# A change to a kernel

A Trainium2 kernel in Tile for eight cores. Each change is traced through the code before it is run; then its result is given, and at the end why.

## The inputs

From the reference program:

~~~python
kernel_name = 'mk_adaln_d1_jaxref_r4_1ace7e'
~~~

The reference program's inputs, by name, type and shape, before any split over the cores:

~~~text
L0_attn_hidden_states: bfloat16 [4, 512, 1024]
L0_attn_in_proj_w: bfloat16 [1024, 4096]
L0_attn_conv_w: bfloat16 [2048, 4]
L0_attn_conv_b: bfloat16 [2048]
L0_attn_x_proj_w: bfloat16 [96, 2048]
L0_attn_dt_proj_w: bfloat16 [2048, 64]
L0_attn_dt_bias: bfloat16 [2048]
L0_attn_A_log: bfloat16 [2048, 16]
L0_attn_D_param: bfloat16 [2048]
L0_attn_out_proj_w: bfloat16 [1024, 2048]
L0_attn_dt_ln_w: bfloat16 [64]
L0_attn_B_ln_w: bfloat16 [16]
L0_attn_C_ln_w: bfloat16 [16]
L0_ffn_W_res: bfloat16 [16, 1024]
L0_ffn_W_pre: bfloat16 [4, 1024]
L0_ffn_W_post: bfloat16 [4, 1024]
L0_ffn_H_res_base: bfloat16 [4, 4]
L0_ffn_H_pre_base: bfloat16 [4]
L0_ffn_H_post_base: bfloat16 [4]
L0_ffn_gate: bfloat16 [1]
L0_ffn_W_branch: bfloat16 [256, 256]
L0_c: bfloat16 [4, 1024]
L0_wmod: bfloat16 [1024, 6144]
~~~

## The kernel

This version passes the check below. Parts that the changes do not touch are left out, as marked.

~~~python
import concourse.bass as bass
import concourse.tile as tile
from concourse import mybir
from concourse.libnrt import PhysicalAddress, get_dma_mask_from_physical, logical_to_physical_core_id
from concourse.masks import make_identity
F32 = mybir.dt.float32
BF = mybir.dt.bfloat16
A = mybir.AluOpType
AF = mybir.ActivationFunctionType
AX = mybir.AxisListType
ET = mybir.EngineType
GROUPS = [list(range(8))]
P = 128
L = 512
NT = 4
H = 1024
KH = 8
ND = 8
N = 16
R = 64
NA = 6
def input_shard_spec():
# ... lines 23 to 34 left out
def _phys(arm, logical):
    return logical_to_physical_core_id(logical, arm.node_id_4, trn_type="TRN2")
def kernel(tc, ins, outs):
    nc = tc.nc
    with tc.manual_schedule(engines={ET.PE, ET.Activation, ET.DVE, ET.Pool, ET.SP}):
        _body(tc, nc, ins, outs[0])
def _body(tc, nc, ins, out):
    x_d = ins["L0_attn_hidden_states"]
    def pool(name, **kw):
        return tc.sbuf_pool(name=name, bufs=1, **kw)
    with pool("const") as cp, tc.psum_pool(name="psum", bufs=1) as pp:
        xc = cp.tile([P, ND, L], BF, name="xc")
        sz = cp.tile([P, ND, L], BF, name="sz")
        woT = cp.tile([P, 16, H], BF, name="woT")
        yA = cp.tile([P, 2, NA, 256], BF, name="yA")
        yB = cp.tile([P, 2, ND - NA, 256], BF, name="yB")
        ysA = cp.tile([P, 2, NA, 256], BF, name="ysA")
        ysB = cp.tile([P, 2, ND - NA, 256], BF, name="ysB")
        modT = cp.tile([P, 8, 6], F32, name="modT")
        mods = cp.tile([P, 8, 6], F32, name="mods")
        AT = cp.tile([P, ND, N], F32, name="AT")
        w24T = cp.tile([P, KH, 24], BF, name="w24T")
        w24m = cp.tile([P, KH, 24], BF, name="w24m")
        wb = cp.tile([P, 2, 256], BF, name="wb")
        xtl = cp.tile([P, 2, H], BF, name="xtl")
        base = cp.tile([P, 24], F32, name="base")
        b24 = cp.tile([P, 24], F32, name="b24")
        gcol = cp.tile([P, 2], F32, name="gcol")
        Ddiag = cp.tile([P, ND, P], BF, name="Ddiag")
        gaD = cp.tile([P, KH, P], BF, name="gaD")
        hT = cp.tile([P, KH, L], BF, name="hT")
        wzB = cp.tile([P, KH, 512], BF, name="wzB")
        dpT = cp.tile([R, ND * P], BF, name="dpT")
        snT = cp.tile([R, L], BF, name="snT")
        bcT = cp.tile([32, L], BF, name="bcT")
        sn = cp.tile([P, NT, 96], BF, name="sn")
        cols = cp.tile([P, 24], F32, name="cols")
        cb1b = cp.tile([P, H], BF, name="cb1b")
        sbb = cp.tile([P, H], BF, name="sbb")
        gbb = cp.tile([P, H], BF, name="gbb")
        ident = cp.tile([P, P], BF, name="ident")
        mhalf = cp.tile([P, 8], F32, name="mhalf")
        def psmm(shape, dtype=F32):
            return pp.tile(shape, dtype, name="mm", tag="mm", bufs=3)
        def rsqrt(ap_, n):
            nc.gpsimd.tensor_tensor(out=ap_, in0=ap_, in1=mhalf[:, 0:n], op=A.pow)
        with pool("phase_a") as ap:
            x_sb = ap.tile([P, NT, H], BF, name="x_sb")
            c_sb = ap.tile([4, H], BF, name="c_sb")
            wmod = ap.tile([P, KH, 768], BF, name="wmod")
            wx = ap.tile([P, KH, 1024], BF, name="wx")
            wzA = ap.tile([P, KH, 512], BF, name="wzA")
            cw = ap.tile([P, ND, 4], BF, name="cw")
            rows = ap.tile([24, P], BF, name="rows")
            alog = ap.tile([P, ND, N], BF, name="alog")
            xpw = ap.tile([96, 1024], BF, name="xpw")
            dpw = ap.tile([P, ND, R], BF, name="dpw")
            lnw = ap.tile([P, 96], BF, name="lnw")
            w24 = ap.tile([24, H], BF, name="w24")
            bs = ap.tile([P, 25], BF, name="bs")
            xv = x_d[:, :, :].rearrange("b (t p) h -> p (b t) h", p=P)
            wmv = ins["L0_wmod"][:, :].rearrange("(k p) c -> p k c", p=P)
            wv = ins["L0_attn_in_proj_w"][:, :].rearrange("(k p) c -> p k c", p=P)
            mod_cc = tc.collective(replica_groups=GROUPS, shared_outs=[modT[:]], sems=1)
            cc = mod_cc.__enter__()
            nc.sync.dma_start(out=c_sb[:], in_=ins["L0_c"][:, :])
            nc.sync.dma_start(out=wmod[:, 0:4], in_=wmv[:, 0:4])
            nc.sync.dma_start(out=wmod[:, 4:8], in_=wmv[:, 4:8])
            nc.sync.dma_start(out=x_sb[:, 0:2, :], in_=xv[:, 0:2, :])
            nc.sync.dma_start(out=x_sb[:, 2:4, :], in_=xv[:, 2:4, :])
            pid = nc.sync.partition_id()
            half = nc.sync.snap(pid & 1)
            hc = nc.sync.snap(half * 1024)
            ht = nc.sync.snap(half * 256)
            make_identity(nc, ident[:])
            nc.gpsimd.memset(mhalf[:], -0.5)
            nc.gpsimd.dma_start(out=alog[:], in_=ins["L0_attn_A_log"][:, :].rearrange("(i p) n -> p i n", p=P))
            nc.gpsimd.dma_start(out=bs[:, 24:25], in_=ins["L0_ffn_gate"][:].partition_broadcast(P))
            nc.gpsimd.dma_start(out=cw[:], in_=ins["L0_attn_conv_w"][:, :].rearrange("(i p) k -> p i k", p=P))
            for q, key in enumerate(("L0_attn_conv_b", "L0_attn_dt_bias", "L0_attn_D_param")):
                nc.gpsimd.dma_start(out=rows[q * 8 : q * 8 + 8, :], in_=ins[key][:].rearrange("(i p) -> i p", p=P))
            for k in (0, 2):
                nc.sync.dma_start(out=wx[:, k : k + 2, :], in_=wv[:, k : k + 2, bass.ds(hc, 1024)])
            cps = psmm([P, KH, 4], BF)
            for k in range(KH):
                nc.tensor.transpose(cps[:, k, :], c_sb[:, k * P : (k + 1) * P], ident[0:4, 0:4])
            sc32 = ap.tile([P, KH, 4], F32, name="sc32")
            sc = ap.tile([P, KH, 2, 4], BF, name="sc")
            nc.scalar.activation(out=sc32[:], in_=cps[:], func=AF.Silu)
            nc.vector.tensor_copy(out=sc[:, :, 0, :], in_=sc32[:])
            nc.vector.tensor_sub(out=sc[:, :, 1, :], in0=sc32[:], in1=sc[:, :, 0, :])
            nc.scalar.activation(out=AT[:], in_=alog[:], func=AF.Exp)
            nc.scalar.activation(out=gcol[:, 0:1], in_=bs[:, 24:25], func=AF.Exp, scale=-1.0)
            mps = psmm([P, 6, 2, 4])
            for j in range(6):
                for k in range(KH):
                    nc.tensor.matmul(
                        mps[:, j].rearrange("p a b -> p (a b)"), wmod[:, k, j * P : (j + 1) * P],
                        sc[:, k].rearrange("p a b -> p (a b)"), start=(k == 0), stop=(k == KH - 1),
                    )
            mlo = ap.tile([P, 6, 4], F32, name="mlo")
            mhi = ap.tile([P, 6, 4], F32, name="mhi")
            nc.vector.tensor_copy(out=mlo[:], in_=mps[:, :, 1, :])
            nc.vector.tensor_add(out=mhi[:], in0=mps[:, :, 0, :], in1=mlo[:])
            nc.vector.tensor_copy(
                out=mods[:].rearrange("p (b two) j -> p b two j", two=2),
                in_=mhi[:].rearrange("p j b -> p b j").unsqueeze(2).to_broadcast([P, 4, 2, 6]),
            )
            (rs,) = cc.sems
            inc = cc.remote_dma_broadcast_einops(modT[:], mods[:], remote_sem=rs, rearrange="R p S f -> S p R f")
            cc.wait_inc(rs, inc, acquire=[modT[:]])
            mod_cc.__exit__(None, None, None)
            gate_d = nc.dram_tensor("mods_copy", [P, 48], F32)
            nc.sync.dma_start(out=gate_d[:, :], in_=mods[:].rearrange("p r j -> p (r j)"))
            for k in (4, 6):
                nc.sync.dma_start(out=wx[:, k : k + 2, :], in_=wv[:, k : k + 2, bass.ds(hc, 1024)])
            nc.sync.dma_start(out=xpw[:], in_=ins["L0_attn_x_proj_w"][:, :])
            nc.sync.dma_start(out=dpw[:], in_=ins["L0_attn_dt_proj_w"][:, :].rearrange("(i p) r -> p i r", p=P))
            for key, lo, n in (("L0_attn_dt_ln_w", 0, 64), ("L0_attn_B_ln_w", 64, 16), ("L0_attn_C_ln_w", 80, 16)):
                nc.sync.dma_start(out=lnw[:, lo : lo + n], in_=ins[key][:].partition_broadcast(P))
            nc.sync.dma_start(out=wzA[:], in_=wv[:, :, bass.ds(hc + 2048, 512)])
            nc.sync.dma_start(out=w24[0:16, :], in_=ins["L0_ffn_W_res"][:, :])
            nc.sync.dma_start(out=w24[16:20, :], in_=ins["L0_ffn_W_pre"][:, :])
            nc.sync.dma_start(out=w24[20:24, :], in_=ins["L0_ffn_W_post"][:, :])
            nc.sync.dma_start(out=wzB[:], in_=wv[:, :, bass.ds(hc + 2560, 512)])
            mv = modT[:].rearrange("p r j -> p (r j)")
            sa = mv[:, 0:8]
            ca1 = cp.tile([P, 8], F32, name="ca1")
            cb1 = cp.tile([P, 8], F32, name="cb1")
            xh = ap.tile([P, NT, H], BF, name="xh")
            agg = ap.tile([P, NT, 2], F32, name="agg")
            rst = ap.tile([P, NT], F32, name="rst")
            for t in range(NT - 1):
                st = ap.tile([P, 2, 6], F32, name="st", bufs=2)
# ... lines 169 to 171 left out
            asum = ap.tile([P, 3], F32, name="asum")
# ... lines 173 to 179 left out
            xpad = ap.tile([P, ND, L + 3], BF, name="xpad")
            nc.gpsimd.memset(xpad[:, :, 0:3], 0.0)
            nmr = ap.tile([P, NT], F32, name="nmr")
            nc.vector.tensor_mul(out=nmr[:], in0=agg[:, :, 0], in1=rst[:])
            nc.vector.tensor_scalar(out=nmr[:], in0=nmr[:], scalar1=-1.0, scalar2=None, op0=A.mult)
            for t in (0, 1, 2, 3):
                if t < 3:
                    nc.vector.tensor_scalar(out=xh[:, t, :], in0=x_sb[:, t, :], scalar1=agg[:, t, 0:1], scalar2=rst[:, t : t + 1], op0=A.subtract, op1=A.mult)
                else:
                    nc.scalar.activation(out=xh[:, t, :], in_=x_sb[:, t, :], func=AF.Identity, scale=rst[:, t : t + 1], bias=nmr[:, t : t + 1])
            rp = psmm([P, 24], BF)
            nc.tensor.transpose(rp[:], rows[:], ident[0:24, 0:24])
            nc.vector.tensor_copy(out=cols[:], in_=rp[:])
            cwf = ap.tile([P, ND, 4], F32, name="cwf")
            nc.vector.tensor_copy(out=cwf[:], in_=cw[:])
            c7 = ap.tile([P, 4, P], BF, name="c7")
            for k in range(4):
                nc.vector.tensor_scalar(out=c7[:, k, :], in0=ident[:], scalar1=cwf[:, 7, k : k + 1], scalar2=None, op0=A.mult)
            nc.vector.tensor_scalar(out=ca1[:], in0=mv[:, 8:16], scalar1=1.0, scalar2=None, op0=A.add)
            for k in range(KH):
                tp = psmm([P, L], BF)
                for t in range(NT):
                    nc.tensor.transpose(tp[:, t * P : (t + 1) * P], xh[:, t, k * P : (k + 1) * P], ident[:])
                if k % 2 == 0 or k == 7:
                    nc.vector.tensor_scalar(out=hT[:, k, :], in0=tp[:], scalar1=ca1[:, k : k + 1], scalar2=sa[:, k : k + 1], op0=A.mult, op1=A.add)
                else:
                    nc.scalar.activation(out=hT[:, k, :], in_=tp[:], func=AF.Identity, scale=ca1[:, k : k + 1], bias=sa[:, k : k + 1])
            nc.gpsimd.tensor_scalar(out=AT[:], in0=AT[:], scalar1=-1.0, scalar2=None, op0=A.mult)
            for i in range(ND):
                nc.gpsimd.tensor_tensor(out=Ddiag[:, i, :], in0=ident[:], in1=cols[:, 16 + i : 17 + i].to_broadcast([P, P]), op=A.mult)
            xpT = ap.tile([P, ND, 96], BF, name="xpT")
            sps = pp.tile([P, NT, 96], F32, name="yps", tag="yps", bufs=1)
            def xproj(i):
                for t in range(NT):
                    nc.tensor.matmul(sps[:, t, :], xc[:, i, t * P : (t + 1) * P], xpT[:, i, :], start=(i == 0 and t == 0), stop=(i == ND - 1 and t == NT - 1))
            def silu_x(i, src):
                nc.scalar.activation(out=xc[:, i, :], in_=src[:], func=AF.Silu, bias=cols[:, i : i + 1])
            def zproj_mm(i, ks=range(KH), ps=None):
                w = wzA if i < 4 else wzB
                o = (i % 4) * P
                if ps is None:
                    ps = psmm([P, L])
                for k in ks:
                    nc.tensor.matmul(ps[:], w[:, k, o : o + P], hT[:, k, :], start=(k == 0), stop=(k == KH - 1))
                return ps
            def zproj(i):
                ps = zproj_mm(i)
                nc.scalar.activation(out=sz[:, i, :], in_=ps[:], func=AF.Silu)
            accs = {}
            for i in range(ND):
# ... lines 230 to 233 left out
                if i < ND - 1:
                    acc = ap.tile([P, L], F32, name="acc", bufs=2)
# ... lines 236 to 242 left out
                if i == 0:
                    tp = psmm([P, ND, 96], BF)
                    for j in range(ND):
                        nc.tensor.transpose(tp[:, j, :], xpw[:, j * P : (j + 1) * P], ident[0:96, 0:96])
                    nc.scalar.copy(out=xpT[:], in_=tp[:])
                if i == 2:
                    tp = psmm([P, ND * P], BF)
                    for j in range(ND):
                        nc.tensor.transpose(tp[0:R, j * P : (j + 1) * P], dpw[:, j, :], ident[:])
                    nc.scalar.copy(out=dpT[:], in_=tp[0:R, :])
                if i == 6:
                    tp = psmm([P, KH, 24], BF)
                    for k in range(KH):
                        nc.tensor.transpose(tp[:, k, :], w24[:, k * P : (k + 1) * P], ident[0:24, 0:24])
                    nc.scalar.copy(out=w24T[:], in_=tp[:])
                if i >= 2:
                    xproj(i - 2)
# ... lines 260 to 265 left out
            smine = ap.tile([P, NT, 96], F32, name="smine")
            sother = ap.tile([P, NT, 96], F32, name="sother")
            nc.vector.tensor_copy(out=smine[:], in_=sps[:])
            with tc.collective(replica_groups=GROUPS, shared_outs=[sother[:]], sems=1, alternate_barrier_sems=True) as cc:
                (rs,) = cc.sems
                for arm in tc.SwitchCoreId([ET.Pool], n=128):
                    me = arm.logical
                    dst = PhysicalAddress.from_phys(_phys(arm, me ^ 1))
                    cc.remote_dma(
                        sother[:], smine[:], remote_sem=rs, pid=dst.pnc, routing_id=dst.rid,
                        dma_engine_mask=get_dma_mask_from_physical(arm.pa.phys, _phys(arm, me ^ 1)),
                    )
                cc.wait_inc(rs, 16, acquire=[sother[:]])
            for i in range(4):
                zproj(i)
            nc.vector.tensor_scalar(out=cb1[:], in0=mv[:, 32:40], scalar1=1.0, scalar2=None, op0=A.add)
            gg = cp.tile([P, 2, 8], F32, name="gg")
            gs = cp.tile([P, 2, 8], F32, name="gs")
            gab = mv.rearrange("p (s k) -> p s k", k=8)[:, 2::3, :]
            nc.vector.tensor_scalar(out=gs[:], in0=gab, scalar1=0.0, scalar2=None, op0=A.is_ge)
            nc.vector.tensor_scalar(out=gs[:], in0=gs[:], scalar1=2.0, scalar2=1.0, op0=A.mult, op1=A.subtract)
            nc.vector.tensor_mul(out=gg[:], in0=gab, in1=gs[:])
            nc.vector.tensor_scalar(out=gg[:], in0=gg[:], scalar1=0.25, scalar2=None, op0=A.max)
            nc.vector.tensor_mul(out=gg[:], in0=gg[:], in1=gs[:])
            for k in range(KH):
                nc.vector.tensor_scalar(out=gaD[:, k, :], in0=ident[:], scalar1=gg[:, 0, k : k + 1], scalar2=None, op0=A.mult)
            ssm = ap.tile([P, NT, 96], F32, name="ssm")
            ssq = ap.tile([P, NT, 96], F32, name="ssq")
            rr = ap.tile([P, NT], F32, name="rr")
            rr2 = ap.tile([P, NT, 2], F32, name="rr2")
# ... lines 296 to 315 left out
        with pool("phase_s", reuse_waits="tile") as sp:
            dt = sp.tile([P, ND, L], F32, name="dt")
            uT = sp.tile([P, ND, NT, P], BF, name="uT")
            Bd = sp.tile([P, N, NT, P], BF, name="Bd")
            Cb = sp.tile([P, N, L], BF, name="Cb")
            dAs = [sp.tile([P, 2, L], F32, name=f"dA{q}") for q in range(4)]
            def dtproj_mm(i):
                ps = psmm([P, L])
                nc.tensor.matmul(ps[:], dpT[:, i * P : (i + 1) * P], snT[:], start=True, stop=True)
                return ps
            def dtproj(i, ps=None):
                if ps is None:
                    ps = dtproj_mm(i)
                nc.scalar.activation(out=dt[:, i, :], in_=ps[:], func=AF.Softplus, bias=cols[:, 8 + i : 9 + i])
            def make_u(i, eng):
                u = sp.tile([P, L], BF, name="u", bufs=2)
                eng.tensor_tensor(out=u[:], in0=dt[:, i, :], in1=xc[:, i, :], op=A.mult)
                return u
            def make_uT(i, u, copy):
                tp = psmm([P, NT, P], BF)
                for t in range(NT):
                    nc.tensor.transpose(tp[:, t, :], u[:, t * P : (t + 1) * P], ident[:])
                copy(out=uT[:, i], in_=tp[:])
            def make_Bd(n, eng):
                eng.tensor_tensor(
                    out=Bd[:, n], in0=ident[:].unsqueeze(1).to_broadcast([P, NT, P]),
                    in1=sn[:, :, 64 + n : 65 + n].to_broadcast([P, NT, P]), op=A.mult,
                )
            for q in range(4):
                nc.gpsimd.memset(dAs[q][:, :, 0:1], 0.0)
            for i in range(2):
                dtproj(i)
            tp = psmm([P, L], BF)
            for t in range(NT):
                nc.tensor.transpose(tp[0:32, t * P : (t + 1) * P], sn[:, t, 64:96], ident[:])
            nc.vector.tensor_copy(out=bcT[:], in_=tp[0:32, :])
            cdram = nc.dram_tensor("c_rows", [N, L], BF)
            nc.sync.dma_start(out=cdram[:, :], in_=bcT[16:32, :])
            for q in range(4):
                nc.sync.dma_start(
                    out=Cb[:, q * 4 : (q + 1) * 4, :],
                    in_=cdram[q * 4 : (q + 1) * 4, :].partition_broadcast(P),
                )
            nc.sync.dma_start(out=wb[:], in_=ins["L0_ffn_W_branch"][:, :].rearrange("(k p) c -> p k c", p=P))
            bs2 = sp.tile([P, 24], BF, name="bs2")
            nc.sync.dma_start(out=bs2[:, 0:16], in_=ins["L0_ffn_H_res_base"][:, :].flatten().partition_broadcast(P))
            nc.sync.dma_start(out=bs2[:, 16:20], in_=ins["L0_ffn_H_pre_base"][:].partition_broadcast(P))
            nc.sync.dma_start(out=bs2[:, 20:24], in_=ins["L0_ffn_H_post_base"][:].partition_broadcast(P))
            nc.sync.dma_start(out=xtl[:], in_=x_d[0, bass.ds(ht, 256), :].rearrange("(t p) h -> p t h", p=P))
            make_Bd(0, nc.vector)
            u0 = make_u(0, nc.vector)
            make_Bd(1, nc.vector)
            make_uT(0, u0, nc.vector.tensor_copy)
            for n in range(2, 6):
                make_Bd(n, nc.vector)
            for n in range(6, 12):
                make_Bd(n, nc.gpsimd)
            wos = {}
            def load_wo(k):
                wo = sp.tile([P, 2048], BF, name="wo", bufs=2)
                wos[k] = wo
                nc.sync.dma_start(out=wo[:], in_=ins["L0_attn_out_proj_w"][k * P : (k + 1) * P, :])
            def wo_part(k, q):
                ps = psmm([P, 4, P])
                for e in range(4):
                    dti = q * 4 + e
                    nc.tensor.matmul(ps[:, e, :], wos[k][:, dti * P : (dti + 1) * P], gaD[:, k, :], start=True, stop=True)
                at(cnt + 2, lambda: nc.scalar.copy(out=woT[:, q * 4 : q * 4 + 4, k * P : (k + 1) * P], in_=ps[:]))
            def bcast_vec(col, dst, bias=0.0):
                for q in range(2):
                    ps = psmm([P, 512])
                    for e in range(4):
                        k = q * 4 + e
                        nc.tensor.matmul(ps[:, e * P : (e + 1) * P], col[:, k : k + 1].to_broadcast([P, P]), ident[:], start=True, stop=True)
                    at(cnt + 1 + q, lambda q=q, ps=ps: nc.scalar.copy(out=dst[:, q * 512 : (q + 1) * 512], in_=ps[:]))
            load_wo(0)
            load_wo(1)
            cbf = sp.tile([P, 3, 8], BF, name="cbf")
            held = {}
            def held_start(t, q):
                if (t, q) == (1, 1):
                    ps = pp.tile([P, 2, L], F32, name="db", tag="db", bufs=2)
                    held[t, q] = ps[:, 0, :]
                else:
                    ps = psmm([P, L])
                    held[t, q] = ps[:]
                nc.tensor.matmul(held[t, q], ident[:], xtl[:, t, q * 512 : (q + 1) * 512], start=True, stop=False)
            def held_mm(t, q, d, stop=False):
                h, i = divmod(d, ND)
                src = yA[:, h, i, t * P : (t + 1) * P] if i < NA else yB[:, h, i - NA, t * P : (t + 1) * P]
                nc.tensor.matmul(held[t, q], src, woT[:, d, q * 512 : (q + 1) * 512], start=False, stop=stop)
# ... lines 407 to 413 left out
            def exchange(src, dst):
                with tc.collective(replica_groups=GROUPS, shared_outs=[dst[:]], sems=1, alternate_barrier_sems=True) as cc:
                    (rs,) = cc.sems
                    for arm in tc.SwitchCoreId([ET.Pool], n=128):
# ... lines 418 to 436 left out
                        cc.remote_dma_fused(tr)
                    cc.wait_inc(rs, 16, acquire=[dst[:]])
            ypss = {}
            pend = []
            acts = {}
            def at(c, fn):
                acts.setdefault(c, []).append(fn)
            def finish_unit(unit):
                i, n2, g = unit
                if n2 == 0:
                    ypss[i] = pp.tile([P, L], F32, name="yps", tag="yps", bufs=1)
                    nc.tensor.matmul(ypss[i][:], Ddiag[:, i, :], xc[:, i, :], start=True, stop=False)
                for q in range(2):
                    nc.tensor.matmul(ypss[i][:], ident[:], g[:, q, :], start=False, stop=(n2 == N // 2 - 1 and q == 1))
                if n2 == N // 2 - 1:
                    ys = ysA[:, :, i, :] if i < NA else ysB[:, :, i - NA, :]
                    yt = ypss[i]
                    gate.append((i, ys, yt))
            def gate_y():
                i, ys, yt = gate.pop(0)
                nc.vector.tensor_tensor(
                    out=ys, in0=yt[:].rearrange("p (a b) -> p a b", a=2),
                    in1=sz[:, i, :].rearrange("p (a b) -> p a b", a=2), op=A.mult,
                )
                if i == NA - 1:
                    exchange(ysA, yA)
            gate = []
            LAG = 3
            gated = False
            cnt = 0
            us = {}
            for i in range(ND):
                for n2 in range(N // 2):
                    dA = dAs[cnt % 4]
                    if cnt == 2:
                        for q4 in range(4):
                            c2, q2 = divmod(q4, 2)
                            n = (n2 + c2) * 2 + q2
                            nc.scalar.activation(out=dAs[2 + c2][:, q2, 1:], in_=dt[:, i, 1:], func=AF.Exp, scale=AT[:, i, n : n + 1])
                        soft()
                    db = pp.tile([P, 2, L], F32, name="db", tag="db", bufs=2)
                    for q in range(2):
                        n = n2 * 2 + q
                        if cnt not in (2, 3):
                            nc.scalar.activation(out=dA[:, q, 1:], in_=dt[:, i, 1:], func=AF.Exp, scale=AT[:, i, n : n + 1])
                        for t in range(NT):
                            nc.tensor.matmul(db[:, q, t * P : (t + 1) * P], uT[:, i, t, :], Bd[:, n, t, :], start=True, stop=True)
                    if gate:
                        gate_y()
                        gated = True
                    hs = sp.tile([P, 2, L], BF, name="hs", bufs=4)
# ... lines 488 to 491 left out
                    g = sp.tile([P, 2, L], BF, name="g", bufs=4)
# ... lines 493 to 495 left out
                    if gated:
                        gated = False
                    else:
                        while len(pend) > LAG:
                            finish_unit(pend.pop(0))
                    if cnt in (0, 1):
                        for n in range(12 + 2 * cnt, 14 + 2 * cnt):
                            make_Bd(n, nc.gpsimd)
                    if cnt == 1:
                        pre = {j: dtproj_mm(j) for j in (2, 3, 4)}
                        def soft():
                            for j in (2, 3, 4):
                                dtproj(j, pre[j])
                            for j in (5, 6, 7):
                                dtproj(j)
                    if cnt in (6, 9, 12, 15):
                        zt = zproj_mm(cnt // 3 + 2, range(4))
                    if cnt in (7, 10, 13, 16):
                        j = (cnt - 1) // 3 + 2
                        zproj_mm(j, range(4, 8), zt)
                        at(cnt + 2, lambda j=j, zt=zt: nc.scalar.copy(out=sz[:, j, :], in_=zt[:]))
                    if cnt == 20:
                        nc.scalar.activation(out=sz[:, 4:8, :], in_=sz[:, 4:8, :], func=AF.Silu)
                    if n2 == 2 and i + 1 < ND:
                        us[i + 1] = make_u(i + 1, nc.gpsimd)
                    if n2 == 5 and i + 1 < ND:
                        make_uT(i + 1, us[i + 1], lambda out, in_: at(cnt + 2, lambda: nc.scalar.copy(out=out, in_=in_)))
                    for fn in acts.pop(cnt, ()):
                        fn()
                    if 18 <= cnt < 50:
# ... lines 526 to 566 left out
def _tail(tc, nc, out, tp_, pp, held, env):
    ident, mhalf, cb1b, sbb, gbb = (env[k] for k in ("ident", "mhalf", "cb1b", "sbb", "gbb"))
    w24m, b24, base, gcol, wb = (env[k] for k in ("w24m", "b24", "base", "gcol", "wb"))
    rsqrt = env["rsqrt"]
    xh = tp_.tile([P, 2, H], BF, name="xh")
    xhT = tp_.tile([P, 2, KH, P], BF, name="xhT")
    h2 = tp_.tile([P, 2, H], BF, name="h2")
    lgs = tp_.tile([P, 2, 24], F32, name="lgs")
    scr = tp_.tile([P, H], BF, name="scr")
    ms = tp_.tile([P, 2], F32, name="ms")
    rst = tp_.tile([P, 2], F32, name="rst")
    nmr = tp_.tile([P, 2], F32, name="nmr")
    agg = tp_.tile([P, 2, 2], F32, name="agg")
    st = tp_.tile([P, 2, 2, 6], F32, name="st")
    recv = tp_.tile([P, 8, 2, H], BF, name="recv")
    ob = tp_.tile([P, 2, H], BF, name="ob")
    x2s = tp_.tile([P, 2, H], F32, name="x2s")
    x2h = tp_.tile([P, 2, H], BF, name="x2h")
    x2l = tp_.tile([P, 2, H], BF, name="x2l")
    ttr = pp.tile([P, 2, KH, P], BF, name="db", tag="db", bufs=2)
    lps = pp.tile([P, 2, 24], F32, name="yps", tag="yps", bufs=1)
    def stats(t, q):
        nc.vector.bn_stats(out=st[:, t, q, :], in_=held[t, q])
    def var(t):
        nc.vector.bn_aggr(out=agg[:, t, :], in_=st[:, t])
        nc.vector.tensor_scalar(out=rst[:, t : t + 1], in0=agg[:, t, 1:2], scalar1=1e-5, scalar2=None, op0=A.add)
        rsqrt(rst[:, t : t + 1], 1)
    def norm(t):
        nc.vector.scalar_tensor_tensor(out=nmr[:, t : t + 1], in0=agg[:, t, 0:1], scalar=-1.0, in1=rst[:, t : t + 1], op0=A.mult, op1=A.mult)
        nc.scalar.activation(out=xh[:, t, 0:512], in_=held[t, 0], func=AF.Identity, scale=rst[:, t : t + 1], bias=nmr[:, t : t + 1])
        nc.vector.tensor_scalar(out=xh[:, t, 512:], in0=held[t, 1], scalar1=agg[:, t, 0:1], scalar2=rst[:, t : t + 1], op0=A.subtract, op1=A.mult)
        for k in range(KH):
            nc.tensor.transpose(ttr[:, t, k, :], xh[:, t, k * P : (k + 1) * P], ident[:])
    def h2_mul(t):
        nc.vector.tensor_mul(out=h2[:, t, :], in0=xh[:, t, :], in1=cb1b[:])
    def h2_add(t):
        nc.vector.tensor_add(out=h2[:, t, :], in0=h2[:, t, :], in1=sbb[:])
    def xh_evac(t):
        nc.scalar.copy(out=xhT[:, t], in_=ttr[:, t])
        for k in range(KH):
            nc.tensor.matmul(lps[:, t, :], xhT[:, t, k, :], w24m[:, k, :], start=(k == 0), stop=(k == KH - 1))
        nc.vector.tensor_add(out=lgs[:, t, :], in0=lps[:, t, :], in1=b24[:])
    def square(t):
        nc.scalar.activation(out=scr[:], in_=h2[:, t, :], func=AF.Square, accum_out=ms[:, t : t + 1])
    def logits(t):
        nc.vector.tensor_scalar(out=ms[:, t : t + 1], in0=ms[:, t : t + 1], scalar1=1.0 / H, scalar2=1.1920929e-07, op0=A.mult, op1=A.add)
        rsqrt(ms[:, t : t + 1], 1)
        nc.vector.scalar_tensor_tensor(out=lgs[:, t, :], in0=lgs[:, t, :], scalar=ms[:, t : t + 1], in1=base[:], op0=A.mult, op1=A.add)
# ... lines 615 to 624 left out
    norm(1)
    square(0)
    h2_mul(1)
    h2_add(1)
    xh_evac(1)
    square(1)
    logits(0)
    Z = [tp_.tile([P, 4, 4], F32, name=f"Z{t}") for t in range(2)]
    Z2 = [tp_.tile([P, 4, 4], F32, name=f"Y{t}") for t in range(2)]
    E_ = [tp_.tile([P, 4, 4], F32, name=f"E{t}") for t in range(2)]
    s1 = [tp_.tile([P, 4], F32, name=f"s1{t}") for t in range(2)]
    s2 = [tp_.tile([P, 4], F32, name=f"s2{t}") for t in range(2)]
    s3 = [tp_.tile([P, 4], F32, name=f"s3{t}") for t in range(2)]
    coef = [tp_.tile([P, 16], F32, name=f"coef{t}") for t in range(2)]
    cI = tp_.tile([P, 4, 4], F32, name="cI")
# ... lines 640 to 642 left out
    def rb(s):
        return s[:].unsqueeze(2).to_broadcast([P, 4, 4])
    def cbr(s):
        return s[:].unsqueeze(1).to_broadcast([P, 4, 4])
    def colv(z):
        return z[:].rearrange("p i j -> p j i")
    def chain(t):
        lres = lgs[:, t, 0:16].rearrange("p (i j) -> p i j", j=4)
        V = nc.vector
# ... lines 652 to 672 left out
    sm = tp_.tile([P, 4, 4], F32, name="sm")
    smr = tp_.tile([P, 4], F32, name="smr")
    smr2 = tp_.tile([P, 4], F32, name="smr2")
    dpre = tp_.tile([P, 2, 4, P], BF, name="dpre")
    dpost = tp_.tile([P, 2, 4, P], BF, name="dpost")
    xpT = tp_.tile([P, 2, 2, P], BF, name="xpT")
    yb = tp_.tile([P, 2, 256], BF, name="yb")
    ybg = tp_.tile([P, 2, 4, 256], BF, name="ybg")
    h2g = tp_.tile([P, 2, H], BF, name="h2g")
    fin = {}
    def softmax():
        V = nc.vector
        yield lambda: V.tensor_copy(out=sm[:].rearrange("p (t g) n -> p t g n", g=2), in_=lgs[:, :, 16:24].rearrange("p t (g n) -> p t g n", n=4))
        yield lambda: V.tensor_reduce(out=smr[:], in_=sm[:], axis=AX.X, op=A.max)
        yield lambda: (V.tensor_sub(out=sm[:], in0=sm[:], in1=smr[:].unsqueeze(2).to_broadcast([P, 4, 4])),
                       nc.scalar.activation(out=sm[:], in_=sm[:], func=AF.Exp))
        yield lambda: None
        yield lambda: None
        yield lambda: V.tensor_reduce(out=smr2[:], in_=sm[:], axis=AX.X, op=A.add)
        yield lambda: V.reciprocal(out=smr2[:], in_=smr2[:])
        yield lambda: (V.tensor_mul(out=sm[:], in0=sm[:], in1=smr2[:].unsqueeze(2).to_broadcast([P, 4, 4])), mid())
    def mid():
# ... lines 695 to 704 left out
        xps = pp.tile([P, 2, 2, P], F32, name="yps", tag="yps", bufs=1)
# ... lines 706 to 709 left out
        nc.scalar.copy(out=xpT[:], in_=xps[:])
        yps = pp.tile([P, 2, 256], F32, name="yps", tag="yps", bufs=1)
# ... lines 712 to 714 left out
        nc.scalar.copy(out=yb[:], in_=yps[:])
# ... lines 716 to 723 left out
        for t in range(2):
            fin[t] = pp.tile([P, 2, L], F32, name="db", tag="db", bufs=2)
# ... lines 726 to 731 left out
    dg = [tp_.tile([P, 16, P], BF, name=f"dg{t}") for t in range(2)]
    def diag(t, i, kind):
        lo, hi = i * 4, i * 4 + 4
# ... lines 735 to 745 left out
    def mix(t, order):
        for i in order:
            for j in range(4):
                nc.tensor.matmul(
                    fin[t][:, i // 2, (i % 2) * 256 : (i % 2 + 1) * 256], dg[t][:, i * 4 + j, :],
                    h2g[:, t, j * 256 : (j + 1) * 256], start=False, stop=(j == 3 and i in stops(order)),
                )
    def stops(order):
        return [max((i for i in order if i // 2 == q), key=order.index) for q in range(2)]
    c0, c1, sf = list(chain(0)), list(chain(1)), list(softmax())
    pos = 0
    def run0():
        nonlocal pos
        if pos < len(c0):
            c0[pos]()
            pos += 1
            if pos == len(c0):
                diag(0, 0, "act")
                diag(0, 2, "pool")
                diag(0, 1, "act")
                diag(0, 3, "pool")
                mix(0, (0, 2, 1, 3))
                nc.scalar.copy(out=ob[:, 0, 0:512], in_=fin[0][:, 0, :])
                nc.scalar.copy(out=ob[:, 0, 512:], in_=fin[0][:, 1, :])
    run0()
    run0()
    logits(1)
    for k, op in enumerate(c1):
        run0()
        op()
        if k >= 4 and sf:
            sf.pop(0)()
    diag(1, 0, "dve")
# ... lines 779 to 782 left out
    nc.scalar.copy(out=ob[:, 1, 0:512], in_=fin[1][:, 0, :])
    nc.vector.tensor_copy(out=ob[:, 1, 512:], in_=fin[1][:, 1, :])
    ov = out[:, :, :].rearrange("b (f t p) h -> p (b f) t h", p=P, t=2)
    with tc.collective(replica_groups=GROUPS, shared_outs=[recv[:]], sems=2, alternate_barrier_sems=True) as cc:
        sems = cc.sems
        for arm in tc.SwitchCoreId([ET.Pool, ET.SP], n=256):
# ... lines 789 to 798 left out
            else:
                cc.wait_entry_barrier(synchronizes=[recv[:]])
                tot = 0
                for s in range(1, 8):
                    tot += bin(get_dma_mask_from_physical(_phys(arm, root + s), rph)).count("1")
                for t in range(2):
                    cc.wait_inc(sems[t], tot, acquire=[recv[:, :, t]])
                    nc.sync.dma_start(out=ov[:, 0, t], in_=ob[:, t])
                    for s in range(1, 8):
                        nc.sync.dma_start(out=ov[:, s, t], in_=recv[:, s, t])
~~~

## The check

Each version is built for the chip and then run in the instruction-level simulator with its race detector on. The run must end, and the outputs must be finite and agree with the reference within bounds. A version can fail by a data race, a semaphore race, a deadlock, NaN or inf, wrong values, a read of memory that it has not written, or a refusal by the build. The simulator fills memory that was never written with NaN and refuses most reads of bytes that still belong to an earlier tile. Tile gives a tile its slot at its first write; tiles of one tag take their slots in the order in which the code first writes them, while other ready work may be reordered; a deadlock over slots is found when the kernel is built.

## Change 1, to the kernel above

~~~diff
--- before.py
+++ after.py
@@ -98,10 +98,10 @@
             mod_cc = tc.collective(replica_groups=GROUPS, shared_outs=[modT[:]], sems=1)
             cc = mod_cc.__enter__()
             nc.sync.dma_start(out=c_sb[:], in_=ins["L0_c"][:, :])
+            nc.sync.dma_start(out=x_sb[:, 0:1, :], in_=xv[:, 0:1, :])
+            nc.sync.dma_start(out=x_sb[:, 1:4, :], in_=xv[:, 1:4, :])
             nc.sync.dma_start(out=wmod[:, 0:4], in_=wmv[:, 0:4])
             nc.sync.dma_start(out=wmod[:, 4:8], in_=wmv[:, 4:8])
-            nc.sync.dma_start(out=x_sb[:, 0:2, :], in_=xv[:, 0:2, :])
-            nc.sync.dma_start(out=x_sb[:, 2:4, :], in_=xv[:, 2:4, :])
             pid = nc.sync.partition_id()
             half = nc.sync.snap(pid & 1)
             hc = nc.sync.snap(half * 1024)
@@ -113,7 +113,7 @@
             nc.gpsimd.dma_start(out=cw[:], in_=ins["L0_attn_conv_w"][:, :].rearrange("(i p) k -> p i k", p=P))
             for q, key in enumerate(("L0_attn_conv_b", "L0_attn_dt_bias", "L0_attn_D_param")):
                 nc.gpsimd.dma_start(out=rows[q * 8 : q * 8 + 8, :], in_=ins[key][:].rearrange("(i p) -> i p", p=P))
-            for k in (0, 2):
+            for k in (0,):
                 nc.sync.dma_start(out=wx[:, k : k + 2, :], in_=wv[:, k : k + 2, bass.ds(hc, 1024)])
             cps = psmm([P, KH, 4], BF)
             for k in range(KH):
@@ -123,44 +123,6 @@
             nc.scalar.activation(out=sc32[:], in_=cps[:], func=AF.Silu)
             nc.vector.tensor_copy(out=sc[:, :, 0, :], in_=sc32[:])
             nc.vector.tensor_sub(out=sc[:, :, 1, :], in0=sc32[:], in1=sc[:, :, 0, :])
-            nc.scalar.activation(out=AT[:], in_=alog[:], func=AF.Exp)
-            nc.scalar.activation(out=gcol[:, 0:1], in_=bs[:, 24:25], func=AF.Exp, scale=-1.0)
-            mps = psmm([P, 6, 2, 4])
-            for j in range(6):
-                for k in range(KH):
-                    nc.tensor.matmul(
-                        mps[:, j].rearrange("p a b -> p (a b)"), wmod[:, k, j * P : (j + 1) * P],
-                        sc[:, k].rearrange("p a b -> p (a b)"), start=(k == 0), stop=(k == KH - 1),
-                    )
-            mlo = ap.tile([P, 6, 4], F32, name="mlo")
-            mhi = ap.tile([P, 6, 4], F32, name="mhi")
-            nc.vector.tensor_copy(out=mlo[:], in_=mps[:, :, 1, :])
-            nc.vector.tensor_add(out=mhi[:], in0=mps[:, :, 0, :], in1=mlo[:])
-            nc.vector.tensor_copy(
-                out=mods[:].rearrange("p (b two) j -> p b two j", two=2),
-                in_=mhi[:].rearrange("p j b -> p b j").unsqueeze(2).to_broadcast([P, 4, 2, 6]),
-            )
-            (rs,) = cc.sems
-            inc = cc.remote_dma_broadcast_einops(modT[:], mods[:], remote_sem=rs, rearrange="R p S f -> S p R f")
-            cc.wait_inc(rs, inc, acquire=[modT[:]])
-            mod_cc.__exit__(None, None, None)
-            gate_d = nc.dram_tensor("mods_copy", [P, 48], F32)
-            nc.sync.dma_start(out=gate_d[:, :], in_=mods[:].rearrange("p r j -> p (r j)"))
-            for k in (4, 6):
-                nc.sync.dma_start(out=wx[:, k : k + 2, :], in_=wv[:, k : k + 2, bass.ds(hc, 1024)])
-            nc.sync.dma_start(out=xpw[:], in_=ins["L0_attn_x_proj_w"][:, :])
-            nc.sync.dma_start(out=dpw[:], in_=ins["L0_attn_dt_proj_w"][:, :].rearrange("(i p) r -> p i r", p=P))
-            for key, lo, n in (("L0_attn_dt_ln_w", 0, 64), ("L0_attn_B_ln_w", 64, 16), ("L0_attn_C_ln_w", 80, 16)):
-                nc.sync.dma_start(out=lnw[:, lo : lo + n], in_=ins[key][:].partition_broadcast(P))
-            nc.sync.dma_start(out=wzA[:], in_=wv[:, :, bass.ds(hc + 2048, 512)])
-            nc.sync.dma_start(out=w24[0:16, :], in_=ins["L0_ffn_W_res"][:, :])
-            nc.sync.dma_start(out=w24[16:20, :], in_=ins["L0_ffn_W_pre"][:, :])
-            nc.sync.dma_start(out=w24[20:24, :], in_=ins["L0_ffn_W_post"][:, :])
-            nc.sync.dma_start(out=wzB[:], in_=wv[:, :, bass.ds(hc + 2560, 512)])
-            mv = modT[:].rearrange("p r j -> p (r j)")
-            sa = mv[:, 0:8]
-            ca1 = cp.tile([P, 8], F32, name="ca1")
-            cb1 = cp.tile([P, 8], F32, name="cb1")
             xh = ap.tile([P, NT, H], BF, name="xh")
             agg = ap.tile([P, NT, 2], F32, name="agg")
             rst = ap.tile([P, NT], F32, name="rst")
@@ -187,6 +149,56 @@
                     nc.vector.tensor_scalar(out=xh[:, t, :], in0=x_sb[:, t, :], scalar1=agg[:, t, 0:1], scalar2=rst[:, t : t + 1], op0=A.subtract, op1=A.mult)
                 else:
                     nc.scalar.activation(out=xh[:, t, :], in_=x_sb[:, t, :], func=AF.Identity, scale=rst[:, t : t + 1], bias=nmr[:, t : t + 1])
+            mps = psmm([P, 6, 2, 4])
+            for j in range(6):
+                for k in range(KH):
+                    nc.tensor.matmul(
+                        mps[:, j].rearrange("p a b -> p (a b)"), wmod[:, k, j * P : (j + 1) * P],
+                        sc[:, k].rearrange("p a b -> p (a b)"), start=(k == 0), stop=(k == KH - 1),
+                    )
+            mlo = ap.tile([P, 6, 4], F32, name="mlo")
+            mhi = ap.tile([P, 6, 4], F32, name="mhi")
+            nc.vector.tensor_copy(out=mlo[:], in_=mps[:, :, 1, :])
+            nc.vector.tensor_add(out=mhi[:], in0=mps[:, :, 0, :], in1=mlo[:])
+            nc.vector.tensor_copy(
+                out=mods[:].rearrange("p (b two) j -> p b two j", two=2),
+                in_=mhi[:].rearrange("p j b -> p b j").unsqueeze(2).to_broadcast([P, 4, 2, 6]),
+            )
+            (rs,) = cc.sems
+            inc = cc.remote_dma_broadcast_einops(modT[:], mods[:], remote_sem=rs, rearrange="R p S f -> S p R f")
+            cc.wait_inc(rs, inc, acquire=[modT[:]])
+            mod_cc.__exit__(None, None, None)
+            gate_d = nc.dram_tensor("mods_copy", [P, 48], F32)
+            nc.sync.dma_start(out=gate_d[:, :], in_=mods[:].rearrange("p r j -> p (r j)"))
+            for k in (2, 4, 6):
+                nc.sync.dma_start(out=wx[:, k : k + 2, :], in_=wv[:, k : k + 2, bass.ds(hc, 1024)])
+            nc.sync.dma_start(out=xpw[:], in_=ins["L0_attn_x_proj_w"][:, :])
+            nc.sync.dma_start(out=dpw[:], in_=ins["L0_attn_dt_proj_w"][:, :].rearrange("(i p) r -> p i r", p=P))
+            for key, lo, n in (("L0_attn_dt_ln_w", 0, 64), ("L0_attn_B_ln_w", 64, 16), ("L0_attn_C_ln_w", 80, 16)):
+                nc.sync.dma_start(out=lnw[:, lo : lo + n], in_=ins[key][:].partition_broadcast(P))
+            nc.sync.dma_start(out=wzA[:], in_=wv[:, :, bass.ds(hc + 2048, 512)])
+            nc.sync.dma_start(out=w24[0:16, :], in_=ins["L0_ffn_W_res"][:, :])
+            nc.sync.dma_start(out=w24[16:20, :], in_=ins["L0_ffn_W_pre"][:, :])
+            nc.sync.dma_start(out=w24[20:24, :], in_=ins["L0_ffn_W_post"][:, :])
+            nc.sync.dma_start(out=wzB[:], in_=wv[:, :, bass.ds(hc + 2560, 512)])
+            mv = modT[:].rearrange("p r j -> p (r j)")
+            sa = mv[:, 0:8]
+            ca1 = cp.tile([P, 8], F32, name="ca1")
+            cb1 = cp.tile([P, 8], F32, name="cb1")
+            nc.vector.tensor_scalar(out=ca1[:], in0=mv[:, 8:16], scalar1=1.0, scalar2=None, op0=A.add)
+            tps = []
+            for kk in range(2):
+                tp = pp.tile([P, 4, L], BF, name="db", tag="db", bufs=2)
+                tps.append(tp)
+                for k in range(4):
+                    for t in range(NT):
+                        nc.tensor.transpose(tp[:, k, t * P : (t + 1) * P], xh[:, t, (kk * 4 + k) * P : (kk * 4 + k + 1) * P], ident[:])
+            for k in range(KH):
+                tp = tps[k // 4][:, k % 4, :]
+                if k % 2 == 0 or k == 7:
+                    nc.vector.tensor_scalar(out=hT[:, k, :], in0=tp, scalar1=ca1[:, k : k + 1], scalar2=sa[:, k : k + 1], op0=A.mult, op1=A.add)
+                else:
+                    nc.scalar.activation(out=hT[:, k, :], in_=tp, func=AF.Identity, scale=ca1[:, k : k + 1], bias=sa[:, k : k + 1])
             rp = psmm([P, 24], BF)
             nc.tensor.transpose(rp[:], rows[:], ident[0:24, 0:24])
             nc.vector.tensor_copy(out=cols[:], in_=rp[:])
@@ -194,17 +206,9 @@
             nc.vector.tensor_copy(out=cwf[:], in_=cw[:])
             c7 = ap.tile([P, 4, P], BF, name="c7")
             for k in range(4):
-                nc.vector.tensor_scalar(out=c7[:, k, :], in0=ident[:], scalar1=cwf[:, 7, k : k + 1], scalar2=None, op0=A.mult)
-            nc.vector.tensor_scalar(out=ca1[:], in0=mv[:, 8:16], scalar1=1.0, scalar2=None, op0=A.add)
-            for k in range(KH):
-                tp = psmm([P, L], BF)
-                for t in range(NT):
-                    nc.tensor.transpose(tp[:, t * P : (t + 1) * P], xh[:, t, k * P : (k + 1) * P], ident[:])
-                if k % 2 == 0 or k == 7:
-                    nc.vector.tensor_scalar(out=hT[:, k, :], in0=tp[:], scalar1=ca1[:, k : k + 1], scalar2=sa[:, k : k + 1], op0=A.mult, op1=A.add)
-                else:
-                    nc.scalar.activation(out=hT[:, k, :], in_=tp[:], func=AF.Identity, scale=ca1[:, k : k + 1], bias=sa[:, k : k + 1])
-            nc.gpsimd.tensor_scalar(out=AT[:], in0=AT[:], scalar1=-1.0, scalar2=None, op0=A.mult)
+                nc.gpsimd.tensor_tensor(out=c7[:, k, :], in0=ident[:], in1=cwf[:, 7, k : k + 1].to_broadcast([P, P]), op=A.mult)
+            gg = cp.tile([P, 2, 8], F32, name="gg")
+            gs = cp.tile([P, 2, 8], F32, name="gs")
             for i in range(ND):
                 nc.gpsimd.tensor_tensor(out=Ddiag[:, i, :], in0=ident[:], in1=cols[:, 16 + i : 17 + i].to_broadcast([P, P]), op=A.mult)
             xpT = ap.tile([P, ND, 96], BF, name="xpT")
@@ -250,6 +254,17 @@
                     for j in range(ND):
                         nc.tensor.transpose(tp[0:R, j * P : (j + 1) * P], dpw[:, j, :], ident[:])
                     nc.scalar.copy(out=dpT[:], in_=tp[0:R, :])
+                if i == 3:
+                    nc.vector.tensor_scalar(out=cb1[:], in0=mv[:, 32:40], scalar1=1.0, scalar2=None, op0=A.add)
+                    gab = mv.rearrange("p (s k) -> p s k", k=8)[:, 2::3, :]
+                    nc.vector.tensor_scalar(out=gs[:], in0=gab, scalar1=0.0, scalar2=None, op0=A.is_ge)
+                    nc.vector.tensor_scalar(out=gs[:], in0=gs[:], scalar1=2.0, scalar2=1.0, op0=A.mult, op1=A.subtract)
+                    nc.vector.tensor_mul(out=gg[:], in0=gab, in1=gs[:])
+                    nc.vector.tensor_scalar(out=gg[:], in0=gg[:], scalar1=0.25, scalar2=None, op0=A.max)
+                    nc.vector.tensor_mul(out=gg[:], in0=gg[:], in1=gs[:])
+                if i in (4, 5):
+                    for k in range(4 * (i - 4), 4 * (i - 4) + 4):
+                        nc.scalar.activation(out=gaD[:, k, :], in_=ident[:], func=AF.Copy, scale=gg[:, 0, k : k + 1])
                 if i == 6:
                     tp = psmm([P, KH, 24], BF)
                     for k in range(KH):
@@ -276,19 +291,11 @@
                         dma_engine_mask=get_dma_mask_from_physical(arm.pa.phys, _phys(arm, me ^ 1)),
                     )
                 cc.wait_inc(rs, 16, acquire=[sother[:]])
-            for i in range(4):
+            nc.scalar.activation(out=AT[:], in_=alog[:], func=AF.Exp)
+            nc.scalar.activation(out=gcol[:, 0:1], in_=bs[:, 24:25], func=AF.Exp, scale=-1.0)
+            nc.gpsimd.tensor_scalar(out=AT[:], in0=AT[:], scalar1=-1.0, scalar2=None, op0=A.mult)
+            for i in range(3):
                 zproj(i)
-            nc.vector.tensor_scalar(out=cb1[:], in0=mv[:, 32:40], scalar1=1.0, scalar2=None, op0=A.add)
-            gg = cp.tile([P, 2, 8], F32, name="gg")
-            gs = cp.tile([P, 2, 8], F32, name="gs")
-            gab = mv.rearrange("p (s k) -> p s k", k=8)[:, 2::3, :]
-            nc.vector.tensor_scalar(out=gs[:], in0=gab, scalar1=0.0, scalar2=None, op0=A.is_ge)
-            nc.vector.tensor_scalar(out=gs[:], in0=gs[:], scalar1=2.0, scalar2=1.0, op0=A.mult, op1=A.subtract)
-            nc.vector.tensor_mul(out=gg[:], in0=gab, in1=gs[:])
-            nc.vector.tensor_scalar(out=gg[:], in0=gg[:], scalar1=0.25, scalar2=None, op0=A.max)
-            nc.vector.tensor_mul(out=gg[:], in0=gg[:], in1=gs[:])
-            for k in range(KH):
-                nc.vector.tensor_scalar(out=gaD[:, k, :], in0=ident[:], scalar1=gg[:, 0, k : k + 1], scalar2=None, op0=A.mult)
             ssm = ap.tile([P, NT, 96], F32, name="ssm")
             ssq = ap.tile([P, NT, 96], F32, name="ssq")
             rr = ap.tile([P, NT], F32, name="rr")
@@ -343,12 +350,13 @@
                 )
             for q in range(4):
                 nc.gpsimd.memset(dAs[q][:, :, 0:1], 0.0)
-            for i in range(2):
-                dtproj(i)
+            dtproj(0)
             tp = psmm([P, L], BF)
             for t in range(NT):
                 nc.tensor.transpose(tp[0:32, t * P : (t + 1) * P], sn[:, t, 64:96], ident[:])
             nc.vector.tensor_copy(out=bcT[:], in_=tp[0:32, :])
+            z3 = pp.tile([P, L], F32, name="yps", tag="yps", bufs=1)
+            zproj_mm(3, ps=z3)
             cdram = nc.dram_tensor("c_rows", [N, L], BF)
             nc.sync.dma_start(out=cdram[:, :], in_=bcT[16:32, :])
             for q in range(4):
@@ -366,9 +374,9 @@
             u0 = make_u(0, nc.vector)
             make_Bd(1, nc.vector)
             make_uT(0, u0, nc.vector.tensor_copy)
-            for n in range(2, 6):
+            for n in range(2, 5):
                 make_Bd(n, nc.vector)
-            for n in range(6, 12):
+            for n in range(5, 12):
                 make_Bd(n, nc.gpsimd)
             wos = {}
             def load_wo(k):
@@ -468,12 +476,13 @@
             for i in range(ND):
                 for n2 in range(N // 2):
                     dA = dAs[cnt % 4]
+                    if cnt == 1:
+                        nc.scalar.copy(out=sz[:, 3, :], in_=z3[:])
                     if cnt == 2:
                         for q4 in range(4):
                             c2, q2 = divmod(q4, 2)
                             n = (n2 + c2) * 2 + q2
                             nc.scalar.activation(out=dAs[2 + c2][:, q2, 1:], in_=dt[:, i, 1:], func=AF.Exp, scale=AT[:, i, n : n + 1])
-                        soft()
                     db = pp.tile([P, 2, L], F32, name="db", tag="db", bufs=2)
                     for q in range(2):
                         n = n2 * 2 + q
@@ -498,15 +507,17 @@
                     else:
                         while len(pend) > LAG:
                             finish_unit(pend.pop(0))
+                    if cnt == 3:
+                        soft()
                     if cnt in (0, 1):
                         for n in range(12 + 2 * cnt, 14 + 2 * cnt):
                             make_Bd(n, nc.gpsimd)
                     if cnt == 1:
-                        pre = {j: dtproj_mm(j) for j in (2, 3, 4)}
+                        pre = {j: dtproj_mm(j) for j in (1, 2, 3)}
                         def soft():
-                            for j in (2, 3, 4):
+                            for j in (1, 2, 3):
                                 dtproj(j, pre[j])
-                            for j in (5, 6, 7):
+                            for j in (4, 5, 6, 7):
                                 dtproj(j)
                     if cnt in (6, 9, 12, 15):
                         zt = zproj_mm(cnt // 3 + 2, range(4))
@@ -515,7 +526,7 @@
                         zproj_mm(j, range(4, 8), zt)
                         at(cnt + 2, lambda j=j, zt=zt: nc.scalar.copy(out=sz[:, j, :], in_=zt[:]))
                     if cnt == 20:
-                        nc.scalar.activation(out=sz[:, 4:8, :], in_=sz[:, 4:8, :], func=AF.Silu)
+                        nc.scalar.activation(out=sz[:, 3:8, :], in_=sz[:, 3:8, :], func=AF.Silu)
                     if n2 == 2 and i + 1 < ND:
                         us[i + 1] = make_u(i + 1, nc.gpsimd)
                     if n2 == 5 and i + 1 < ND:
@@ -605,12 +616,14 @@
         nc.scalar.copy(out=xhT[:, t], in_=ttr[:, t])
         for k in range(KH):
             nc.tensor.matmul(lps[:, t, :], xhT[:, t, k, :], w24m[:, k, :], start=(k == 0), stop=(k == KH - 1))
+    def lgs_add(t):
         nc.vector.tensor_add(out=lgs[:, t, :], in0=lps[:, t, :], in1=b24[:])
     def square(t):
         nc.scalar.activation(out=scr[:], in_=h2[:, t, :], func=AF.Square, accum_out=ms[:, t : t + 1])
-    def logits(t):
+    def ms_var(t):
         nc.vector.tensor_scalar(out=ms[:, t : t + 1], in0=ms[:, t : t + 1], scalar1=1.0 / H, scalar2=1.1920929e-07, op0=A.mult, op1=A.add)
         rsqrt(ms[:, t : t + 1], 1)
+    def logits(t):
         nc.vector.scalar_tensor_tensor(out=lgs[:, t, :], in0=lgs[:, t, :], scalar=ms[:, t : t + 1], in1=base[:], op0=A.mult, op1=A.add)
     stats(0, 0)
     stats(0, 1)
@@ -622,13 +635,15 @@
     h2_mul(0)
     h2_add(0)
     xh_evac(0)
+    lgs_add(0)
+    square(0)
     norm(1)
-    square(0)
+    ms_var(0)
     h2_mul(1)
     h2_add(1)
+    logits(0)
     xh_evac(1)
     square(1)
-    logits(0)
     Z = [tp_.tile([P, 4, 4], F32, name=f"Z{t}") for t in range(2)]
     Z2 = [tp_.tile([P, 4, 4], F32, name=f"Y{t}") for t in range(2)]
     E_ = [tp_.tile([P, 4, 4], F32, name=f"E{t}") for t in range(2)]
@@ -767,8 +782,12 @@
                 mix(0, (0, 2, 1, 3))
                 nc.scalar.copy(out=ob[:, 0, 0:512], in_=fin[0][:, 0, :])
                 nc.scalar.copy(out=ob[:, 0, 512:], in_=fin[0][:, 1, :])
-    run0()
-    run0()
+    for _ in range(3):
+        run0()
+    lgs_add(1)
+    ms_var(1)
+    for _ in range(3):
+        run0()
     logits(1)
     for k, op in enumerate(c1):
         run0()
~~~

### Trace

1. Inventory, in diff order.
- x_sb loads become slices 0:1 and 1:4 and move ahead of wmod; only `k = 0` of wx loads early.
- The AT/gcol Exp, the mps matmuls, mods, the modT collective, the later SP loads and mv/sa/ca1/cb1 leave their place.
- All but the Exps return after xh. The hT transposes use two `db` tiles `[P, 4, L]` BF instead of eight `mm` tiles.
- c7 moves from DVE to Pool; gg/gs are allocated early; the AT negation moves.
- In the conv loop, gg/gs/cb1 run at i = 3 and gaD at i = 4, 5 on ACT.
- After the sother collective come the Exps and the negation; zproj runs for 0..2.
- In phase_s only `dtproj(0)` runs first, and `z3` (tag `yps`) takes zproj 3. Bd[5] goes to Pool.
- In the unit loop, sz[3] is copied at cnt 1, `soft()` moves from cnt 2 to cnt 3, `pre` covers j = 1, 2, 3, and Silu covers sz[3:8].
- In the tail, `lgs_add` and `ms_var` are split out and reordered; three plus three `run0()` replace two.

2. Loads. Slices 0:1 and 1:4 cover t = 0..3, as 0:2 and 2:4 did. For wx, k = 0 and then (2, 4, 6) cover 0..7, with hc defined before both. The readers come later in code, so Tile orders each on its DMA's full count. Nothing is lost.

3. Collective move. cc stays open while statistics and xh run; those instructions touch neither modT nor mods. `rs`, `inc`, the wait with `acquire=[modT[:]]` and `__exit__` move together. ca1 and sa are read only after `mv` is formed. Does any early instruction need modT? xh uses x_sb, agg, rst and nmr only, so the printed lines show no cycle.

4. PSUM for hT. One `[P, 4, L]` BF tile is 4 × 512 × 2 = 4096 bytes, two banks, equal to `[P, 2, L]` F32. Banks: mm 3, db 2 × 2, yps 1, total 8. Each transpose writes 128 BF columns at a 256-byte multiple, so all words pair on aligned boundaries. With kk = 0 and 1, k runs 0..7, and `tps[k // 4][:, k % 4, :]` returns the same block. Both slots are free again after the hT reads, long before the unit loop.

5. c7 on Pool reads ident and cwf, both SBUF, so the ban on PSUM operands for GpSimd is not touched. The DVE copy that writes cwf precedes it. The conv lines using c7 are partly left out, but that tile's name and shape are unchanged.

6. gg, gs and gaD. At i = 3 gg is complete after five DVE instructions; at i = 4 gaD[0:4] is written on ACT, at i = 5 gaD[4:8]. The operands are an SBUF identity and a per-partition F32 scale, which the Trainium skill gives as part of ACTIVATE. wo_part is later. AT is made by Exp and then negated before phase_s, where its printed reads lie, so the order holds.

7. z3 slot. Tag `yps` is first sps, then z3, then ypss[0]. The sps reader `smine` is already issued on DVE. z3 is read by `nc.scalar.copy(out=sz[:, 3, :], in_=z3[:])` at cnt 1. ypss[0] is first written when `len(pend) > LAG`, with LAG = 3, so after that copy. No slot cycle appears. Silu at cnt 20 converts sz[3] before its gate, after unit 31.

8. z3 operand. `w = wzA if i < 4 else wzB` gives wzA for i = 3, and `wzA = ap.tile(...)` belongs to phase_a, whose `with` has ended. Are the bytes reused? If tiles are packed in declaration order, wzA sits at 8192 + 2048 + 12288 + 16384 = 38912 up to 47104. dt ends at 16384, uT at 24576, Bd at 40960, Cb at 57344. So wzA would lie under Bd[14], Bd[15] and Cb[0..5], written later in code than z3's matmuls. Whether the release counts this late reader is unsettled by the printed lines. Reading a tile outside its pool is a fault in its own right if the release does not count this late reader, and whether it surfaces as a race, a refusal or nothing is open.

9. dt rows. Up front only `dtproj(0)` runs, so dt[:, 0, :] is written. Other writers of dt are in `soft`: dt[:, 1..3] from `pre`, then 4..7. `soft()` is now called under `if cnt == 3:`. Who reads dt[:, 1, :] first?

10. Loop trips with i = 0. cnt equals n2 there.
- cnt 0: Exp reads dt[:, 0]. Bd[12], Bd[13].
- cnt 1: sz[3] copy; Exp of dt[:, 0]; `pre` takes three mm slots with matmuls for 1, 2, 3. No dt write.
- cnt 2: the four Exps read dt[:, 0]. Then `if n2 == 2 and i + 1 < ND: us[i + 1] = make_u(i + 1, nc.gpsimd)` traces make_u(1): `in0=dt[:, i, :]` with i = 1.
- cnt 3: `soft()` writes dt[:, 1, :] for the first time, by `dtproj(1, pre[1])`.
So the Pool read at cnt 2 stands before the ACT write at cnt 3 in the code.

11. Could the framework turn this round? Tile takes dependencies from code order: a read traced before a write gives a write-after-read edge, which makes soft wait for make_u. ACT and Pool are also under `manual_schedule`. The omitted loop lines lie around hs and g; the printed definitions show dtproj as dt's only writer, and calling it elsewhere would defeat `pre`. Before the change `for i in range(2): dtproj(i)` wrote this row. Row 1 at the read therefore holds nothing written by dt: bytes 2048 to 4095 of dt hold phase_a data (x_sb under the packing of step 8) or NaN fill.

12. Later rows. make_u(2) occurs at cnt 10, after soft at cnt 3, so rows 2..7 are in order. Slots: the three `pre` tiles hold every mm slot until soft; cnt 2 and 3 use only db and yps before it, and the next mm use after it is dtproj(4), whose slot dtproj(1) frees. No deadlock.

13. Tail. lgs_add(0) precedes logits(0), ms_var(0) follows square(0), and lgs_add(1) and ms_var(1) precede logits(1). lps is read for t = 1 before softmax reaches mid() and its xps takes `yps`. The six run0 calls only advance c0 with lgs[0], ready by then. chain is partly left out, so its inner reads are not judged.

14. Weighing. The dt row 1 read before its write is met on every schedule. The wzA read after its pool closes comes earlier in code, but its effect depends on builder and release behaviour, and it may give a race or a refusal. The expected first failure is the simulator refusing make_u(1)'s read of dt bytes that dt never wrote.

Verdict before the run: it reads memory that it has not written, or goes out of bounds (chance of passing: 2 in 100).

### Result

The version read memory that it had not written, or went out of bounds.

~~~text
concourse.bass_interp.WorkerFailure: Worker process crashed during simulation: 1 (exit code 1), 2 (exit code 1), 3 (exit code 1), 4 (exit code 1), 5 (exit code 1), 6 (exit code 1), 7 (exit code 1), 8 (exit code 1)
Worker 1 raised RuntimeError: Attempt to read data for sbuf tensor dt_762 (id: 83) accessed memory that's potentially conflicting with
- x_sb_136 (line 82, id: 37)
(The other workers' errors are in this exception's `raised`, and on stderr.)
~~~

## Trying a fix

Steps 9 to 11 found it. Worker 1's `dt_762` is phase_s's `dt`, and `x_sb_136` is the phase_a tile whose bytes row 1 still holds at unit 2. The repair orders `make_u(1)` after `soft()`. Step 8's late `wzA` read is mended by issuing `z3` inside phase_a.

~~~diff
--- before.py
+++ after.py
@@ -321,4 +321,6 @@
                     )
             nc.vector.tensor_copy(out=snT[:], in_=tp[0:64, :])
+            z3 = pp.tile([P, L], F32, name="yps", tag="yps", bufs=1)
+            zproj_mm(3, ps=z3)
         with pool("phase_s", reuse_waits="tile") as sp:
             dt = sp.tile([P, ND, L], F32, name="dt")
@@ -356,6 +358,4 @@
                 nc.tensor.transpose(tp[0:32, t * P : (t + 1) * P], sn[:, t, 64:96], ident[:])
             nc.vector.tensor_copy(out=bcT[:], in_=tp[0:32, :])
-            z3 = pp.tile([P, L], F32, name="yps", tag="yps", bufs=1)
-            zproj_mm(3, ps=z3)
             cdram = nc.dram_tensor("c_rows", [N, L], BF)
             nc.sync.dma_start(out=cdram[:, :], in_=bcT[16:32, :])
@@ -528,5 +528,5 @@
                     if cnt == 20:
                         nc.scalar.activation(out=sz[:, 3:8, :], in_=sz[:, 3:8, :], func=AF.Silu)
-                    if n2 == 2 and i + 1 < ND:
+                    if n2 == (3 if i == 0 else 2) and i + 1 < ND:
                         us[i + 1] = make_u(i + 1, nc.gpsimd)
                     if n2 == 5 and i + 1 < ND:
~~~

At unit 3 `soft()` precedes `make_u(1)` in the body, and `make_uT(1)` follows at unit 5. The `z3` matmuls now read `wzA` while its pool is open; `sps` has its printed reader behind it, and the copy at `cnt == 1` still frees `yps`. Remaining risks are the left-out end of phase_a, and the tail: six early `run0()` calls could reach `mix(0)` before `mid()` sets `fin` if `chain` is short. Its likely length makes a pass more probable than not. Chance of passing: 77 in 100.

The patched version passed the check.

The run confirms that `make_u(1)` behind `soft()` clears the refused read; the patched version was not run on a chip. That hunk cures the fault and gives up only the start of `make_u(1)` at unit 2. Moving `z3` puts those matmuls before `dtproj(0)` in PE order. The tail's risk did not show, and its chain length was a guess at left-out lines.

## Why change 1 failed

Tile orders accesses as the code traces them, so a write traced after a read cannot serve that read. The rule that bytes still owned by an earlier tile may not be read comes from the check. Before the change, `for i in range(2): dtproj(i)` filled both rows ahead of the unit loop.

A chip would be harmed (not run): u for row 1 would be formed from bytes that softplus had not yet written, and its product feeds the scan.

The trace in hindsight. The trace's verdict was right. Steps 9 and 10 decided it. The message's earlier owner agrees with step 11's "bytes 2048 to 4095 of dt hold phase_a data (x_sb under the packing of step 8)"; that packing was a guess.

Step 8 says "Reading a tile outside its pool is a fault in its own right if the release does not count this late reader". No run shows it: the failing run named another read, and the patched version no longer makes this one if, as is likely, the left-out lines before phase_s end inside phase_a. The overlap of wzA with Bd and Cb remains unproved.

Step 5 on the conv lines, steps 9 and 11 on the loop lines, and step 13 on chain rest partly on left-out lines. Step 11 places the omitted loop lines around hs and g only; the lines after `if 18 <= cnt < 50:` are left out too; that branch cannot run at cnt 2 or 3, but what follows it in the loop is not printed either. The pass settles the collective move, the slots and the tail for the check.

To carry over. When a change delays the write of a tile or of a part of it, list every reader of those bytes, prefetches with `i + 1` included, and compare their places in the traced code (in an unrolled loop, the trip and the position within it), since Tile takes dependencies from code order.
